# A change to a kernel

A Trainium2 kernel in Tile for eight cores. Each change is traced through the code before it is run; then its result is given, and at the end why.

## The inputs

From the reference program:

~~~python
kernel_name = 'mk_decoder_preln_d1_seqx_r8_3c7f6a'
~~~

The reference program's inputs, by name, type and shape, before any split over the cores:

~~~text
x: bfloat16 [64, 128, 128]
ctx_1024: bfloat16 [64, 77, 128]
L0_attn_Wq: bfloat16 [128, 128]
L0_attn_bq: bfloat16 [128]
L0_attn_Wk: bfloat16 [128, 128]
L0_attn_bk: bfloat16 [128]
L0_attn_Wv: bfloat16 [128, 128]
L0_attn_bv: bfloat16 [128]
L0_attn_Wo: bfloat16 [128, 128]
L0_attn_bo: bfloat16 [128]
L0_xattn_Wq: bfloat16 [16, 128, 8]
L0_xattn_bq: bfloat16 [16, 8]
L0_xattn_Wk: bfloat16 [16, 128, 8]
L0_xattn_bk: bfloat16 [16, 8]
L0_xattn_Wv: bfloat16 [16, 128, 8]
L0_xattn_bv: bfloat16 [16, 8]
L0_xattn_Wo: bfloat16 [128, 128]
L0_xattn_bo: bfloat16 [128]
L0_ffn_router_w: bfloat16 [128, 8]
L0_ffn_up_w: bfloat16 [7, 128, 512]
L0_ffn_gate_w: bfloat16 [7, 128, 512]
L0_ffn_down_w: bfloat16 [7, 512, 128]
L0_ffn_shared_up_w: bfloat16 [128, 512]
L0_ffn_shared_gate_w: bfloat16 [128, 512]
L0_ffn_shared_down_w: bfloat16 [512, 128]
~~~

## The kernel

This version passes the check below.

~~~python
import numpy as np
import ml_dtypes
import concourse.bass as bass
from concourse import mybir
from concourse.libnrt import get_dma_mask_from_physical, logical_to_physical_core_id, PhysicalAddress
BF = mybir.dt.bfloat16
F32 = mybir.dt.float32
I32 = mybir.dt.int32
U16 = mybir.dt.uint16
ACT = mybir.ActivationFunctionType
OP = mybir.AluOpType
AX = mybir.AxisListType
PSUM = bass.MemoryType.PSUM
ALL = ("core_a", "core_b", "hbm")
NB, S, D, H, DH, T = 8, 128, 128, 16, 8, 77
NE, HID = 8, 512
RW = 132
NOV = 7
SCALE = DH ** -0.5
SHIFT = 32.0
BOUND2 = ((74.0 + SHIFT) / SCALE) ** 2
def input_shard_spec():
    return {"x": (ALL, None, None), "ctx_1024": (ALL, None, None)}
def _consts():
    p = np.arange(128)
    d = p % 8
    ident = np.eye(128, dtype=np.float32)
    rot_t = np.zeros((128, 128), np.float32)
    for e in range(128):
        if e % 8 < 4:
            rot_t[e + 4, e] = -1.0
        else:
            rot_t[e - 4, e] = 1.0
    tri = np.triu(np.ones((128, 128), np.float32), 1)
    blk = (p[:, None] // 8 == p[None, :] // 8).astype(np.float32)
    cb = np.concatenate([ident, rot_t, tri, blk], 1).astype(ml_dtypes.bfloat16)
    inv = 1.0 / 10000.0 ** ((d % 4).astype(np.float32) / 4.0)
    ang = inv[:, None].astype(np.float32) * np.arange(128, dtype=np.float32)[None, :]
    hm = np.stack([(p % 32) // 8 == j for j in range(4)], 1).astype(np.float32)
    cf = np.concatenate([np.cos(ang), np.sin(ang), hm], 1).astype(np.float32)
    e8, s7 = np.arange(8.0), np.arange(7.0)
    rows = [1024 * e8, 8 - e8,
            np.tile(128 * (s7 + 1), (7, 1)).ravel(),
            (np.arange(7)[None, :] <= np.arange(6)[:, None]).ravel() * 1.0,
            np.repeat(s7, 6),
            128 * (1 + s7)]
    row = np.concatenate(rows)
    cr = np.concatenate([np.tile(row, (128, 1)), p[:, None] + 128.0 * e8[None, :]], 1).astype(np.float32)
    ci = np.tile(np.arange(1024, dtype=np.float16), (128, 1))
    return cb, cf, cr, ci
def kernel(tc, ins, outs):
    nc = tc.nc
    out = outs[0]
    cb_np, cf_np, cr_np, ci_np = _consts()
    NR = cr_np.shape[1]
    cb_d = nc.inline_tensor(cb_np, name="cst_b")
    cf_d = nc.inline_tensor(cf_np, name="cst_f")
    cr_d = nc.inline_tensor(cr_np, name="cst_r")
    ci_d = nc.inline_tensor(ci_np, name="cst_i")
    disp = nc.dram_tensor("disp", [NE * 1024, RW], U16)
    from contextlib import ExitStack
    with ExitStack() as es:
        cp = es.enter_context(tc.tile_pool(name="const", bufs=1))
        wk = es.enter_context(tc.tile_pool(name="work", bufs=2))
        x_sb = cp.tile([128, NB, D], BF, name="x_sb")
        xr = ins["x"][:, :, :].rearrange("b s d -> s b d")
        cb = cp.tile([128, 512], BF, name="cb")
        cf = cp.tile([128, 260], F32, name="cf")
        wq = cp.tile([128, 4, 128], BF, name="wq")
        brow = cp.tile([1, 8, 128], BF, name="brow")
        ctx_sb = cp.tile([T, NB, D], BF, name="ctx_sb")
        xw = cp.tile([128, 4, 128], BF, name="xw")
        rw = cp.tile([128, NE], BF, name="rw")
        upw = cp.tile([128, NE, HID], BF, name="upw")
        gtw = cp.tile([128, NE, HID], BF, name="gtw")
        dnw = cp.tile([128, NE, 4, D], BF, name="dnw")
        def row(eng, i, ap):
            eng.dma_start(brow[:, i], ap.rearrange("(o d) -> o d", o=1))
        crow = cp.tile([128, 2, 128], BF, name="crow")
        rrow = cp.tile([128, 4, 128], BF, name="rrow")
        nc.vector.memset(rrow[:], 0.0)
        ones256 = cp.tile([128, 256], BF, name="ones256")
        nc.vector.memset(ones256[:], 1.0)
        nc.vector.memset(crow[:], 0.0)
        nc.sync.dma_start(wq[:, 0], ins["L0_attn_Wq"][:, :])
        nc.scalar.dma_start(cb[:, 0:256], cb_d[:, 0:256])
        nc.sync.dma_start(x_sb[:, 0:2], xr[:, 0:2])
        nc.scalar.dma_start(wq[:, 1], ins["L0_attn_Wk"][:, :])
        nc.sync.dma_start(rrow[0:1, 2], ins["L0_attn_bq"][:].rearrange("(o d) -> o d", o=1))
        nc.scalar.dma_start(x_sb[:, 2:8], xr[:, 2:8])
        nc.sync.dma_start(rrow[0:1, 3], ins["L0_attn_bk"][:].rearrange("(o d) -> o d", o=1))
        nc.scalar.preload_act_table_set("natural_log_exp_and_others")
        nc.sync.dma_start(cf[:], cf_d[:, :])
        nc.sync.dma_start(cb[:, 256:512], cb_d[:, 256:512])
        nc.sync.dma_start(wq[:, 2], ins["L0_attn_Wv"][:, :])
        nc.sync.dma_start(wq[:, 3], ins["L0_attn_Wo"][:, :])
        nc.sync.dma_start(ctx_sb[:], ins["ctx_1024"][:, :, :].rearrange("b s d -> s b d"))
        row(nc.sync, 5, ins["L0_xattn_bk"][:, :].rearrange("h k -> (h k)"))
        row(nc.sync, 2, ins["L0_attn_bv"][:])
        nc.sync.dma_start(crow[1:2, 0], ins["L0_attn_bo"][:].rearrange("(o d) -> o d", o=1))
        for i, n in enumerate(["Wk", "Wv", "Wq"]):
            nc.gpsimd.dma_start(xw[:, (i + 1) % 3].rearrange("d (h k) -> d h k", h=H), ins["L0_xattn_" + n][:, :, :].rearrange("h d k -> d h k"))
        for i, n in ((4, "bq"), (6, "bv")):
            row(nc.sync, i, ins["L0_xattn_" + n][:, :].rearrange("h k -> (h k)"))
        nc.sync.dma_start(crow[1:2, 1], ins["L0_xattn_bo"][:].rearrange("(o d) -> o d", o=1))
        nc.sync.dma_start(xw[:, 3], ins["L0_xattn_Wo"][:, :])
        nc.sync.dma_start(rw[:], ins["L0_ffn_router_w"][:, :])
        cr = cp.tile([128, NR], F32, name="cr")
        nc.sync.dma_start(cr[:], cr_d[:, :])
        zz = cp.tile([128, 14 * RW], U16, name="zz")
        nc.gpsimd.memset(zz[:], 0)
        for i in range(4):
            nc.sync.dma_start(disp[i * 1792:(i + 1) * 1792, :].rearrange("(p j) c -> p (j c)", p=128), zz[:])
        nc.sync.dma_start(gtw[:, 7], ins["L0_ffn_shared_gate_w"][:, :])
        nc.sync.dma_start(upw[:, 7], ins["L0_ffn_shared_up_w"][:, :])
        nc.sync.dma_start(dnw[:, 7], ins["L0_ffn_shared_down_w"][:, :].rearrange("(c h) d -> h c d", h=128))
        nc.sync.dma_start(gtw[:, 0:7], ins["L0_ffn_gate_w"][:, :, :].rearrange("e d h -> d e h"))
        nc.sync.dma_start(upw[:, 0:7], ins["L0_ffn_up_w"][:, :, :].rearrange("e d h -> d e h"))
        for e in range(7):
            nc.sync.dma_start(dnw[:, e], ins["L0_ffn_down_w"][e, :, :].rearrange("(c h) d -> h c d", h=128))
        ci = cp.tile([128, 1024], mybir.dt.float16, name="ci")
        nc.sync.dma_start(ci[:], ci_d[:, :])
        ident, rot2, ones_r = cb[:, 0:128], cb[:, 0:256], ones256[:, 0:128]
        rot_t, tri = cb[:, 128:256], cb[:, 256:384]
        offs = np.cumsum([0, 8, 8, 49, 42, 42, 7, 8])
        c_reg, c_ramp, c_thr, c_le, c_s, c_row, c_tok = [cr[:, offs[i]:offs[i + 1]] for i in range(7)]
        csT, hm = cf[:, 0:256].rearrange("p (z s) -> p z s", z=2), cf[:, 256:260]
        blk = cb[:, 384:512]
        wT = cp.tile([128, 6, 128], BF, name="wT")
        bcol = cp.tile([128, 8], F32, name="bcol")
        bcb = cp.tile([128, 6], BF, name="bcb")
        x1 = cp.tile([128, NB, D], F32, name="x1")
        x2 = cp.tile([128, NB, D], F32, name="x2")
        yT = cp.tile([128, 3, NB * S], BF, name="yT")
        vm = cp.tile([128, NB, H, 9], BF, name="vm")
        kT = cp.tile([128, NB * S], BF, name="kT")
        qbd = cp.tile([128, 2, 4, NB * S], BF, name="qbd")
        ctxT = cp.tile([128, NB * T], BF, name="ctxT")
        kxT = cp.tile([128, NB * T], BF, name="kxT")
        vx = cp.tile([T, NB, H, 9], BF, name="vx")
        rls = cp.tile([128, 8, 2, H], F32, name="rls")
        warm = cp.tile([128, 128], BF, name="warm")
        nc.vector.memset(warm[:], 0.0)
        gb = cp.tile([128, 8], F32, name="gb")
        kxm = cp.tile([128, 1], F32, name="kxm")
        half = cp.tile([128, 2], F32, name="half")
        nc.gpsimd.memset(half[:], -0.5)
        eps = cp.tile([128, 1], F32, name="eps")
        nc.vector.memset(eps[:], 1e-5)
        nc.vector.memset(vm[:, :, :, 8:9], 1.0)
        nc.vector.memset(vx[:, :, :, 8:9], 1.0)
        stage = cp.tile([128, 8, NB * D], BF, name="stage")
        with tc.tile_pool(name="pt", bufs=1, space=PSUM) as pt, tc.tile_pool(name="spool", bufs=2, space=PSUM) as spool, \
                tc.tile_pool(name="opool", bufs=1, space=PSUM) as opool, tc.tile_pool(name="fpool", bufs=1, space=PSUM) as fpool, tc.tile_pool(name="ppool", bufs=8) as ppool, tc.tile_pool(name="hp", bufs=6) as hp:
            one11 = ones256[0:1, 0:1]
            def bias_cols(ps, lo, idx):
                for i, bi in enumerate(idx):
                    nc.tensor.matmul(ps[:, lo + i:lo + i + 1], brow[:, bi], one11, start=True, stop=True)
            def wprep_qk():
                wps = pt.tile([128, 512], F32, name="wps", tag="pa")
                nc.tensor.matmul(wps[:, 0:256], wq[:, 0], rot2, start=True, stop=True)
                nc.tensor.matmul(wps[:, 256:512], wq[:, 1], rot2, start=True, stop=True)
                fill(4)
                nc.scalar.copy(wT[:, 0:2].rearrange("p a b -> p (a b)"), wps[:, 0:256])
                nc.vector.tensor_copy(wT[:, 2:4].rearrange("p a b -> p (a b)"), wps[:, 256:512])
                b_ = rrow[0:1, 2:4].rearrange("p w (h z d) -> p (w h) z d", z=2, d=4)
                r_ = rrow[0:1, 0:2].rearrange("p w (h z d) -> p (w h) z d", z=2, d=4)
                nc.gpsimd.tensor_scalar(r_[:, :, 0], b_[:, :, 1], -1.0, 1.0, op0=OP.mult, op1=OP.mult)
                nc.gpsimd.tensor_copy(r_[:, :, 1], b_[:, :, 0])
            fpt = [fpool.tile([128, 512], F32, name="fp", tag="fp")]
            wtile = fpt[0][:, 384:512]
            def fill(n):
                for i in range(n):
                    nc.tensor.matmul(wtile, warm[:], warm[:], start=True, stop=True)
            def wprep_vo():
                wps = pt.tile([128, 512], F32, name="wps2", tag="pa")
                nc.tensor.matmul(wps[:, 0:128], wq[:, 2], ident, start=True, stop=True)
                nc.tensor.matmul(wps[:, 128:256], wq[:, 3], ident, start=True, stop=True)
                nc.scalar.copy(wT[:, 4:6].rearrange("p a b -> p (a b)"), wps[:, 0:256])
            def wprep_x1():
                bps = pt.tile([128, 512], F32, name="bps2", tag="pa")
                bias_cols(bps, 0, [4, 2, 6])
                late.append(lambda: nc.scalar.copy(bcol[:, 4:5], bps[:, 0:1]))
                late.append(lambda: nc.scalar.copy(bcb[:, 4:6], bps[:, 1:3]))
            def wprep_x2():
                bps = pt.tile([128, 512], F32, name="bps3", tag="pa")
                nc.tensor.matmul(bps[0:1, 0:128], bcb[:, 4:5], wT[:, 5], start=True, stop=True)
                nc.tensor.matmul(bps[0:1, 128:256], bcb[:, 5:6], xw[:, 3], start=True, stop=True)
                late.append(lambda: nc.scalar.copy(crow[0:1].rearrange("p a b -> p (a b)"), bps[0:1, 0:256]))
            def ln_stats(src, ps, fin=True):
                n = 2 * len(ps)
                mv = wk.tile([128, 6, 2], F32, name="mv", bufs=6)
                st = wk.tile([128, 6, 6], F32, name="st", bufs=4)
                for i in range(n):
                    nc.vector.bn_stats(st[:, i], src[:, 2 * ps[0] + i])
                for i in range(n):
                    nc.vector.bn_aggr(mv[:, i], st[:, i])
                rstd = wk.tile([128, 6], F32, name="rstd", bufs=6)
                if fin:
                    ln_rstd(mv, rstd, n)
                return mv, rstd
            def ln_parts(src, p):
                mv = wk.tile([128, 6, 2], F32, name="mv", bufs=6)
                st = wk.tile([128, 6, 6], F32, name="st", bufs=4)
                rstd = wk.tile([128, 6], F32, name="rstd", bufs=6)
                nc.vector.bn_stats(st[:, 0], src[:, 2 * p])
                return [lambda: nc.vector.bn_stats(st[:, 1], src[:, 2 * p + 1]), lambda: nc.vector.bn_aggr(mv[:, 0], st[:, 0]),
                        lambda: nc.vector.bn_aggr(mv[:, 1], st[:, 1])], (mv, rstd)
            def ln_rstd(mv, rstd, n=2):
                lv = wk.tile([128, 6], F32, name="lv", bufs=4)
                nc.scalar.activation(lv[:, 0:n], mv[:, 0:n, 1], ACT.Ln, bias=eps[:])
                nc.scalar.activation(rstd[:, 0:n], lv[:, 0:n], ACT.Exp, scale=-0.5)
            def ln_rstd_pool(mv, rstd):
                ve = wk.tile([128, 2], F32, name="ve", bufs=4)
                nc.gpsimd.tensor_scalar(ve[:], mv[:, 0:2, 1], 1e-5, 1.0, op0=OP.add, op1=OP.mult)
                nc.gpsimd.tensor_tensor(rstd[:, 0:2], ve[:], half[:], op=OP.pow)
            def ln_y(src, p, mv, rstd, o, eng, y=None):
                if y is None:
                    y = wk.tile([128, 2, D], BF, name="y", bufs=4)
                if eng == "pool":
                    nm = wk.tile([128, 2], F32, name="nm", bufs=4)
                    nc.gpsimd.tensor_scalar(nm[:], mv[:, o:o + 2, 0], -1.0, 1.0, op0=OP.mult, op1=OP.mult)
                for i in range(2):
                    if eng == "pool":
                        nc.gpsimd.tensor_scalar(y[:, i], src[:, 2 * p + i], nm[:, i:i + 1], rstd[:, o + i:o + i + 1], op0=OP.add, op1=OP.mult)
                    else:
                        nc.vector.tensor_scalar(y[:, i], src[:, 2 * p + i], mv[:, o + i, 0:1], rstd[:, o + i:o + i + 1], op0=OP.subtract, op1=OP.mult)
                return y
            def ln_tp(y, eng):
                tp = pt.tile([128, 512], BF, name="tp", tag="pa" if eng == "act" else "pd")
                for i in range(2):
                    nc.tensor.transpose(tp[:, i * 128:(i + 1) * 128], y[:, i, 0:D], ident)
                return tp
            late = []
            def flush():
                for f in late:
                    f()
                del late[:]
            def ln_t(y, p, ph, eng):
                tp = ln_tp(y, eng)
                dst = yT[:, ph, p * 256:(p + 1) * 256]
                if eng == "act":
                    late.append(lambda: nc.scalar.copy(dst, tp[:, 0:256]))
                else:
                    nc.vector.tensor_copy(dst, tp[:, 0:256])
            def masks(ph, p, qr, hv, npool=0):
                for j in range(4):
                    qo = qbd[:, ph, j, p * 256:(p + 1) * 256]
                    if j < npool:
                        nc.gpsimd.tensor_scalar(qo, qr[:], hv[:, j:j + 1], 1.0, op0=OP.mult, op1=OP.mult)
                    else:
                        nc.vector.tensor_scalar(qo, qr[:], hv[:, j:j + 1], None, op0=OP.mult)
            def square(sq, src, eng):
                eng.tensor_tensor(sq, src, src, op=OP.mult)
            def guard(ph, p, qr, sq, npool=0, between=()):
                n = 2 - ph
                np_ = pt.tile([128, n, 256], F32, name="n2", tag="pd")
                nc.tensor.matmul(np_[:].rearrange("p a q -> p (a q)"), blk, sq[:, 0:n].rearrange("p a q -> p (a q)"), start=True, stop=True)
                mq = wk.tile([128, 2], F32, name="mq", bufs=3)
                nc.vector.tensor_reduce(mq[:, 0:n], np_[:], axis=AX.X, op=OP.max)
                fs = list(between)
                if fs:
                    fs.pop(0)()
                g_ = gb[:, 4 * ph + p:4 * ph + p + 1]
                nc.vector.tensor_tensor(g_, mq[:, 0:1], kxm[:] if ph else mq[:, 1:2], op=OP.mult)
                if fs:
                    fs.pop(0)()
                hv = wk.tile([128, 4], F32, name="hv", bufs=3)
                nc.vector.scalar_tensor_tensor(hv[:], g_.to_broadcast([128, 4]), BOUND2, hm, op0=OP.is_le, op1=OP.mult)
                if fs:
                    fs.pop(0)()
                masks(ph, p, qr, hv, npool)
            def proj(p, w, tag="pd"):
                ps = slice(p * 256, (p + 1) * 256)
                qp = pt.tile([128, 2, 256], F32, name="qp", tag=tag)
                for z in range(2):
                    nc.tensor.matmul(qp[:, z], rrow[:, w if z else 2 + w], ones256[:], start=True, stop=False)
                    nc.tensor.matmul(qp[:, z], wT[:, 2 * w + z], yT[:, 0, ps], start=False, stop=True)
                return qp
            def rope(p, w, qp, dst):
                tt = wk.tile([128, 2, 256], BF, name="tt", bufs=4)
                nc.vector.tensor_tensor(tt[:].rearrange("p z (b s) -> p z b s", b=2), qp[:].rearrange("p z (b s) -> p z b s", b=2),
                                        csT.unsqueeze(2).to_broadcast([128, 2, 2, 128]), op=OP.mult)
                nc.vector.tensor_tensor(dst, tt[:, 0], tt[:, 1], op=OP.add)
            def query(p):
                return wk.tile([128, 256], BF, name="qr", bufs=4), wk.tile([128, 2, 256], BF, name="sq", bufs=4)
            def keys(p):
                return kT[:, p * 256:(p + 1) * 256]
            def prep_v(p):
                vp = pt.tile([128, 2, 128], F32, name="vp", tag="pa")
                for i in range(2):
                    nc.tensor.matmul(vp[:, i], yT[:, 0, (2 * p + i) * 128:(2 * p + i + 1) * 128], wT[:, 4], start=True, stop=True)
                late.append(lambda: nc.scalar.copy(vm[:, 2 * p:2 * p + 2, :, 0:8].rearrange("p b h d -> p (b h) d"), vp[:].rearrange("p b (h d) -> p (b h) d", h=H)))
            def xproj(p, qr):
                qp = pt.tile([128, 256], F32, name="xqp", tag="pd")
                nc.tensor.matmul(qp[:], xw[:, 0], yT[:, 1, p * 256:(p + 1) * 256], start=True, stop=True)
                nc.vector.tensor_scalar(qr[:], qp[:], bcol[:, 4:5], None, op0=OP.add)
            def ctx_s():
                prep["sqk"] = wk.tile([128, NB * T], BF, name="sqk", bufs=1)
                prep["mk"] = wk.tile([128, 2], F32, name="mk", bufs=1)
                square(prep["sqk"][:], kxT[:], nc.vector)
            def ctx_n(g):
                np_ = pt.tile([128, 512], F32, name="n2k", tag="pd")
                nc.tensor.matmul(np_[:, 0:4 * T], blk, prep["sqk"][:, g * 4 * T:(g + 1) * 4 * T], start=True, stop=True)
                mk = prep["mk"]
                nc.vector.tensor_reduce(mk[:, g:g + 1], np_[:, 0:4 * T], axis=AX.X, op=OP.max)
                if g == 1:
                    nc.vector.tensor_tensor(kxm[:], mk[:, 0:1], mk[:, 1:2], op=OP.max)
            def ctx_t():
                tp = pt.tile([128, 640], BF, name="ctp", tag="pa")
                for b in range(NB):
                    nc.tensor.transpose(tp[:, b * 80:b * 80 + T], ctx_sb[:, b], ident[0:T, 0:T])
                late.append(lambda: nc.scalar.copy(ctxT[:].rearrange("p (b t) -> p b t", b=8), tp[:].rearrange("p (b t) -> p b t", b=8)[:, :, 0:T]))
            def ctx_k(g):
                n4 = 4 * T
                kp = pt.tile([128, 512], F32, name="ckp", tag="pa")
                if g == 0:
                    bias_cols(kp, 400, [5])
                nc.tensor.matmul(kp[:, 0:n4], xw[:, 1], ctxT[:, g * n4:(g + 1) * n4], start=True, stop=True)
                if g == 0:
                    late.append(lambda: nc.scalar.copy(bcol[:, 5:6], kp[:, 400:401]))
                late.append(lambda: nc.scalar.activation(kxT[:, g * n4:(g + 1) * n4], kp[:, 0:n4], ACT.Identity, bias=bcol[:, 5:6]))
            def ctx_v(g):
                vp = pt.tile([128, 4, 128], F32, name="cvp", tag="pa")
                for b in range(4):
                    nc.tensor.matmul(vp[0:T, b], ctxT[:, (4 * g + b) * T:(4 * g + b + 1) * T], xw[:, 2], start=True, stop=True)
                late.append(lambda: nc.scalar.copy(vx[:, 4 * g:4 * g + 4, :, 0:8].rearrange("p b h d -> p (b h) d"), vp[0:T].rearrange("p b (h d) -> p (b h) d", h=H)))
            cfg = [(kT, vm, 128, x_sb, x1), (kxT, vx, T, x1, x2)]
            pbs, sps, fps = {}, {}, {}
            def score(t, k):
                ph, p = divmod(t, 4)
                kt, nk = cfg[ph][0], cfg[ph][2]
                b = 2 * p + k // 2
                sp = sps[t, k] = spool.tile([128, 2, 4, 128], F32, name="sp", tag="sp")
                for gg in range(2):
                    g = 2 * (k % 2) + gg
                    nc.tensor.matmul(sp[0:nk, gg], kt[32 * g:32 * g + 32, b * nk:(b + 1) * nk],
                                     qbd[32 * g:32 * g + 32, ph, :, b * 128:(b + 1) * 128], start=True, stop=True)
            def expo(t, k):
                ph, p = divmod(t, 4)
                nk = cfg[ph][2]
                if k % 2 == 0:
                    pbs[t, k // 2] = ppool.tile([128, H, 128], BF, name="pb")
                sp = sps.pop((t, k))
                pq = pbs[t, k // 2][0:nk, 8 * (k % 2):8 * (k % 2) + 8]
                nc.scalar.activation(pq.rearrange("p h q -> p (h q)"), sp[0:nk].rearrange("p a h q -> p (a h q)"), ACT.Exp, scale=SCALE, bias=-SHIFT)
                if ph == 0:
                    nc.gpsimd.affine_select(pq, pq, pattern=[[0, 8], [1, 128]], compare_op=OP.is_ge, fill=0.0, base=0, channel_multiplier=-1)
            def av(t, bi):
                ph, p = divmod(t, 4)
                vt, nk = cfg[ph][1:3]
                if bi == 0:
                    fps[t, 0] = opool.tile([128, 2, H, 9], F32, name="ol", tag="ol")
                pb = pbs.pop((t, bi))
                for h in range(H):
                    nc.tensor.matmul(fps[t, 0][:, bi, h], pb[0:nk, h], vt[:, 2 * p + bi, h], start=True, stop=True)
            def norm(t):
                ol = fps.pop((t, 0))
                rl = rls[:, t]
                nc.vector.reciprocal(rl, ol[:, :, :, 8])
                on = fps[t, 1] = wk.tile([128, 2, H, 8], BF, name="on", bufs=3)
                nc.vector.tensor_tensor(on[:], ol[:, :, :, 0:8], rl.unsqueeze(3).to_broadcast([128, 2, H, 8]), op=OP.mult)
            def otr(t, act=False):
                on = fps.pop((t, 1))
                fp = fps[t, 2] = fpt[0]
                tp = fp[:, 0:128].bitcast(BF)
                for bi in range(2):
                    nc.tensor.transpose(tp[:, bi * 128:(bi + 1) * 128], on[:, bi].rearrange("p h d -> p (h d)"), ident)
                oT = fps[t, 3] = wk.tile([128, 256], BF, name="oT", bufs=3)
                (nc.scalar.copy if act else nc.vector.tensor_copy)(oT[:], tp[:, 0:256])
            def wout(t):
                ph, p = divmod(t, 4)
                fp, oT = fps.pop((t, 2)), fps.pop((t, 3))
                wo = wT[:, 5] if ph == 0 else xw[:, 3]
                res, dst = cfg[ph][3:]
                yp = fp[:, 128:384].rearrange("p (b d) -> p b d", b=2)
                for bi in range(2):
                    nc.tensor.matmul(yp[:, bi], ones_r, crow[:, ph], start=True, stop=False)
                    nc.tensor.matmul(yp[:, bi], oT[:, bi * 128:(bi + 1) * 128], wo, start=False, stop=True)
                nc.vector.tensor_tensor(dst[:, 2 * p:2 * p + 2], yp, res[:, 2 * p:2 * p + 2], op=OP.add)
            oh = cp.tile([128, NB, NE], BF, name="oh")
            yext = []
            for p in range(4):
                ye_ = cp.tile([128, 2, RW], BF, name=f"yext{p}")
                yext.append(ye_)
            scat = []
            def router(p, tag="pd"):
                lp = pt.tile([128, 2, 2, NE], F32, name="lp", tag=tag)
                mx, m2, sm, pr = [wk.tile([128, 2], F32, name=n) for n in ("mx", "m2", "sm", "pr")]
                lm, ex, rr, ps = [wk.tile([128, 2, NE], F32, name=n) for n in ("lm", "ex", "rr", "ps")]
                sl = wk.tile([128, 2], I32, name="sl")
                ohp = oh[:, 2 * p:2 * p + 2]
                pos = lp[:, 1]
                wide = lambda v: v[:].unsqueeze(2).to_broadcast([128, 2, NE])
                def r0():
                    for i in range(2):
                        b = 2 * p + i
                        nc.tensor.matmul(lp[:, 0, i], yT[:, 2, b * 128:(b + 1) * 128], rw[:], start=True, stop=True)
                    nc.vector.tensor_reduce(mx[:], lp[:, 0], axis=AX.X, op=OP.max)
                def r1():
                    nc.vector.tensor_tensor(lm[:], lp[:, 0], wide(mx), op=OP.subtract)
                    nc.scalar.activation(ex[:], lm[:], ACT.Exp)
                def r2():
                    nc.vector.scalar_tensor_tensor(rr[:], lm[:], 0.0, c_ramp.unsqueeze(1).to_broadcast([128, 2, NE]), op0=OP.is_ge, op1=OP.mult)
                def r3():
                    nc.vector.tensor_reduce(m2[:], rr[:], axis=AX.X, op=OP.max)
                def r4():
                    nc.vector.tensor_tensor(ohp, rr[:], wide(m2), op=OP.is_equal)
                    nc.tensor.matmul(pos.rearrange("p i e -> p (i e)"), tri, ohp.rearrange("p i e -> p (i e)"), start=True, stop=False, skip_group_check=True)
                    for j in range(2 * p):
                        nc.tensor.matmul(pos, ones_r, oh[:, j:j + 1].to_broadcast([128, 2, NE]), start=False, stop=False, skip_group_check=True)
                    nc.tensor.matmul(pos[:, 1], ones_r, oh[:, 2 * p], start=False, stop=True, skip_group_check=True)
                def e3():
                    nc.vector.tensor_reduce(sm[:], ex[:], axis=AX.X, op=OP.add)
                def e4():
                    nc.vector.reciprocal(pr[:], sm[:])
                def e5():
                    nc.vector.tensor_single_scalar(yext[p][:].bitcast(F32)[:, :, 64], pr[:], 2.0, op=OP.mult)
                def p0():
                    nc.vector.tensor_tensor(ps[:], pos, c_reg.unsqueeze(1).to_broadcast([128, 2, NE]), op=OP.add)
                def p1():
                    nc.vector.tensor_tensor(ps[:], ps[:], ohp, op=OP.mult)
                def p2():
                    with nc.allow_low_precision("row indices below 8192 are exact"):
                        nc.vector.tensor_reduce(sl[:], ps[:], axis=AX.X, op=OP.add)
                def sc():
                    for i in range(2):
                        ins_ = nc.gpsimd.indirect_dma_start(out=disp[:, :], out_offset=bass.IndirectOffsetOnAxis(ap=sl[:, i:i + 1], axis=0),
                                                            in_=yext[p][:, i].bitcast(U16), in_offset=None)
                        for prev in scat:
                            tc.declare_no_dep(ins_.ins, prev.ins, reason="the rows of distinct tokens are distinct")
                        scat.append(ins_)
                return [r0, r1, r2, r3, r4, e3, p0, e4, p1, e5, p2, sc]
            def run(fs):
                for f in fs:
                    f()
            hs = {}
            def hidden_mm(g, c):
                gs = slice(g * 512, (g + 1) * 512)
                if (4 * g + c) % 3 == 2:
                    gp, up = [pt.tile([128, 512], F32, name="gu_" + t_, tag=t_) for t_ in ("pa", "pd")]
                else:
                    gu = spool.tile([128, 2, 512], F32, name="gu", tag="sp")
                    gp, up = gu[:, 0], gu[:, 1]
                nc.tensor.matmul(gp[:, 0:512], gtw[:, 7, c * 128:(c + 1) * 128], yT[:, 2, gs], start=True, stop=True)
                nc.tensor.matmul(up[:, 0:512], upw[:, 7, c * 128:(c + 1) * 128], yT[:, 2, gs], start=True, stop=True)
                sg = hp.tile([128, 512], BF, name="sg")
                nc.scalar.activation(sg[:], gp[:, 0:512], ACT.Silu)
                hs[g, c] = up, sg
            def hidden_hd(g, c):
                up, sg = hs[g, c]
                hd = hs[g, c] = hp.tile([128, 512], BF, name="hd", bufs=14)
                nc.vector.tensor_tensor(hd[:], up[:, 0:512], sg[:], op=OP.mult)
            def residual(q):
                xb = hs[q] = hp.tile([128, 2, 128], BF, name="xb", bufs=4)
                nc.gpsimd.tensor_copy(xb[:], x2[:, 2 * q:2 * q + 2])
            def down(g):
                a = hs["acc", g] = fpool.tile([128, 4, 128], F32, name="acc1", tag="fp") if g else opool.tile([128, 4, 128], F32, name="acc0", tag="ol")
                for i in range(4):
                    o = 256 * (i // 2) + i % 2
                    for c in range(4):
                        nc.tensor.matmul(a[:, i], hs[g, c][:, o:o + 255:2], dnw[:, 7, c], start=(c == 0 and i == 0), stop=False, skip_group_check=True)
                for q in (2 * g, 2 * g + 1):
                    for bi in range(2):
                        for j in range(2):
                            nc.tensor.matmul(a[64 * bi:64 * bi + 64, (q % 2) * 2 + j], ident[:, j:128:2], hs[q][:, bi], start=False, stop=False, skip_group_check=True)
            def check():
                rf = rls[:].rearrange("p t b h -> p (t b h)")
                ok = cp.tile([128, 264], BF, name="ok")
                okp = cp.tile([128, 1], BF, name="okp")
                def c0():
                    nc.vector.tensor_single_scalar(ok[:, 256:264], gb[:], BOUND2, op=OP.is_le)
                    nc.vector.tensor_single_scalar(ok[:, 0:256], rf, 1e-36, op=OP.is_ge)
                def c1():
                    nc.vector.scalar_tensor_tensor(ok[:, 0:256], rf, 1e30, ok[:, 0:256], op0=OP.is_le, op1=OP.mult)
                def c2():
                    nc.vector.tensor_reduce(okp[:], ok[:], axis=AX.X, op=OP.min)
                def c3():
                    okn = pt.tile([1, 1], F32, name="okn", tag="pd")
                    nc.tensor.matmul(okn[:], okp[:], ones256[:, 0:1], start=True, stop=True)
                    nc.vector.tensor_copy(flag[:], okn[:])
                return [c0, c1, c2, c3]
            flag = cp.tile([1, 1], I32, name="flag")
            def plan(between=(), tag="pd"):
                fs = list(between)
                def gap():
                    if fs:
                        fs.pop(0)()
                tot = pt.tile([128, NE], F32, name="tot", tag=tag)
                for i in range(NB):
                    nc.tensor.matmul(tot[:], ones_r, oh[:, i], start=(i == 0), stop=(i == NB - 1))
                sc = wk.tile([1, 8, 64], F32, name="sc", bufs=1)
                NT = sc[:, 1, 0:7]
                nc.vector.tensor_tensor(sc[:, 0, 0:49].rearrange("o (e k) -> o e k", k=7), tot[0:1, 0:7].unsqueeze(2).to_broadcast([1, 7, 7]),
                                        c_thr[0:1].rearrange("o (e k) -> o e k", k=7), op=OP.is_gt)
                gap()
                nc.vector.tensor_reduce(NT, sc[:, 0, 0:49].rearrange("o (e k) -> o e k", k=7), axis=AX.X, op=OP.add)
                gap()
                nc.vector.tensor_tensor(sc[:, 2, 0:42].rearrange("o (e f) -> o e f", f=7), NT.unsqueeze(1).to_broadcast([1, 6, 7]),
                                        c_le[0:1].rearrange("o (e f) -> o e f", f=7), op=OP.mult)
                nc.vector.tensor_reduce(sc[:, 3, 0:6], sc[:, 2, 0:42].rearrange("o (e f) -> o e f", f=7), axis=AX.X, op=OP.add)
                gap()
                ind = sc[:, 4, 0:42].rearrange("o (s e) -> o s e", e=6)
                nc.vector.tensor_tensor(ind, sc[:, 3, 0:6].unsqueeze(1).to_broadcast([1, 7, 6]), c_s[0:1].rearrange("o (s e) -> o s e", e=6), op=OP.is_le)
                nc.vector.tensor_reduce(sc[:, 5, 0:7], ind, axis=AX.X, op=OP.add)
                gap()
                nc.vector.tensor_tensor(sc[:, 6, 0:42].rearrange("o (s e) -> o s e", e=6), ind, NT[:, 0:6].unsqueeze(1).to_broadcast([1, 7, 6]), op=OP.mult)
                nc.vector.tensor_reduce(sc[:, 7, 0:7], sc[:, 6, 0:42].rearrange("o (s e) -> o s e", e=6), axis=AX.X, op=OP.add)
                gap()
                dyn = wk.tile([1, 2, 8], I32, name="dyn", bufs=1)
                nc.vector.tensor_single_scalar(dyn[:, 0, 0:7], sc[:, 5, 0:7], 512.0, op=OP.mult)
                nc.vector.scalar_tensor_tensor(sc[:, 7, 8:15], sc[:, 7, 0:7], -128.0, c_row[0:1], op0=OP.mult, op1=OP.add)
                nc.vector.scalar_tensor_tensor(dyn[:, 1, 0:7], sc[:, 5, 0:7], 1024.0, sc[:, 7, 8:15], op0=OP.mult, op1=OP.add)
                while fs:
                    gap()
                return dyn
            def slow_scores(t, bi):
                ph, p = divmod(t, 4)
                kt, nk = cfg[ph][0], cfg[ph][2]
                b = 2 * p + bi
                pb = pbs[t, bi] = ppool.tile([128, H, 128], BF, name="pb")
                for g in range(4):
                    sp = spool.tile([128, 2, 4, 128], F32, name="sp", tag="sp")
                    for j in range(4):
                        nc.tensor.matmul(sp[:, 0, j, 0:nk], qbd[32 * g:32 * g + 32, ph, j, b * 128:(b + 1) * 128],
                                         kt[32 * g:32 * g + 32, b * nk:(b + 1) * nk], start=True, stop=True)
                    ss = wk.tile([128, 4, 128], F32, name="ss")
                    nc.vector.tensor_copy(ss[:, :, 0:nk], sp[:, 0, :, 0:nk])
                    if ph == 0:
                        nc.gpsimd.affine_select(ss[:], ss[:], pattern=[[0, 4], [-1, 128]], compare_op=OP.is_ge, fill=-3.0e38, base=0, channel_multiplier=1)
                    smx = wk.tile([128, 4], F32, name="smx")
                    nc.vector.tensor_reduce(smx[:], ss[:, :, 0:nk], axis=AX.X, op=OP.max)
                    nc.vector.tensor_tensor(ss[:, :, 0:nk], ss[:, :, 0:nk], smx[:].unsqueeze(2).to_broadcast([128, 4, nk]), op=OP.subtract)
                    pn = wk.tile([128, 4, 128], BF, name="pn")
                    nc.scalar.activation(pn[:, :, 0:nk], ss[:, :, 0:nk], ACT.Exp, scale=SCALE)
                    tq = spool.tile([128, 2, 4, 128], F32, name="sp", tag="sp")
                    tb = tq[:, 0].rearrange("p a b -> p (a b)").bitcast(BF)
                    for j in range(4):
                        nc.tensor.transpose(tb[0:nk, j * 128:(j + 1) * 128], pn[:, j, 0:nk], ident)
                    nc.vector.tensor_copy(pb[0:nk, 4 * g:4 * g + 4].rearrange("p h q -> p (h q)"), tb[0:nk, 0:512])
            def slow():
                for i in range(4):
                    nc.sync.dma_start(disp[i * 1792:(i + 1) * 1792, :].rearrange("(p j) c -> p (j c)", p=128), zz[:])
                del scat[:]
                hs.clear()
                fpt[0] = fpool.tile([128, 512], F32, name="fp", tag="fp")
                for t in range(8):
                    ph, p = divmod(t, 4)
                    qr, _ = query(p)
                    if ph == 0:
                        rope(p, 0, proj(p, 0), qr[:])
                    else:
                        mv, rs = ln_stats(x1, [p])
                        ln_t(ln_y(x1, p, mv, rs, 0, "dve"), p, 1, "dve")
                        xproj(p, qr)
                    masks(ph, p, qr, hm)
                    for bi in range(2):
                        slow_scores(t, bi)
                        av(t, bi)
                    norm(t)
                    otr(t)
                    wout(t)
                for p in range(4):
                    mv, rs = ln_stats(x2, [p])
                    ln_y(x2, p, mv, rs, 0, "dve", yext[p][:, :, 0:D])
                    ln_t(yext[p], p, 2, "dve")
                    run(router(p))
            E_ = mybir.EngineType
            with tc.manual_schedule(engines={E_.PE, E_.Activation, E_.DVE, E_.Pool}):
                lnx, prep, ys = {}, {}, {}
                def prep_q(p, act=False):
                    qp = proj(p, 0)
                    prep[p] = qr, sq = query(p)
                    if act:
                        nc.scalar.square(sq[:, 0], qp[:, 0])
                    rope(p, 0, qp, qr[:])
                    if not act:
                        square(sq[:, 0], qr[:], nc.vector)
                def prep_k(p, act=False):
                    kp = proj(p, 1, "pa" if act else "pd")
                    if act:
                        nc.scalar.square(prep[p][1][:, 1], kp[:, 0])
                    rope(p, 1, kp, keys(p))
                    if not act:
                        square(prep[p][1][:, 1], keys(p), nc.vector)
                fill(26)
                mv0, rs0 = ln_stats(x_sb, [0])
                wprep_qk()
                y0 = ln_y(x_sb, 0, mv0, rs0, 0, "dve")
                ln_t(y0, 0, 0, "act")
                flush()
                mv3, rs3 = ln_stats(x_sb, [1, 2, 3])
                fill(4)
                prep_q(0, True)
                prep_k(0, True)
                for q in (1, 2, 3):
                    ys[q] = ln_y(x_sb, q, mv3, rs3, 2 * q - 2, "pool")
                guard(0, 0, *prep[0], 0)
                ln_t(ys.pop(1), 1, 0, "act")
                flush()
                wprep_vo()
                prep_q(1)
                prep_v(0)
                flush()
                score(0, 0)
                FILL = [2, 2, 2, 2, 0, 0, 0, 0]
                side = {(0, 0): lambda: ln_t(ys.pop(2), 2, 0, "act"), (0, 1): lambda: prep_v(1), (0, 2): lambda: ln_t(ys.pop(3), 3, 0, "act"),
                        (0, 3): wprep_x1, (1, 0): wprep_x2, (1, 1): ctx_t, (1, 2): lambda: ctx_k(0), (1, 3): lambda: ctx_k(1),
                        (2, 0): lambda: prep_v(2), (2, 2): lambda: ctx_v(0), (2, 3): lambda: ctx_v(1), (3, 0): lambda: prep_v(3)}
                prepare = {(0, 0): lambda: prep_k(1), (0, 1): lambda: guard(0, 1, *prep[1]), (0, 2): lambda: prep_q(2), (0, 3): lambda: prep_k(2),
                           (1, 0): lambda: guard(0, 2, *prep[2]), (1, 2): lambda: prep_q(3), (1, 3): lambda: prep_k(3), (2, 0): lambda: guard(0, 3, *prep[3]),
                           (2, 1): ctx_s, (2, 2): lambda: ctx_n(0), (2, 3): lambda: ctx_n(1)}
                def beat(t, k):
                    expo(t, k)
                    flush()
                    if (t, k) != (7, 3):
                        score(*divmod(4 * t + k + 1, 4))
                def extra(t, k):
                    for d in (side, prepare):
                        if (t, k) in d:
                            d[t, k]()
                for t in range(8):
                    beat(t, 0)
                    if 3 <= t < 7:
                        prep[t + 1] = qr, sq = query(t - 3)
                        xproj(t - 3, qr)
                        square(sq[:, 0], qr[:], nc.vector)
                    if t >= 2:
                        wout(t - 2)
                        src, q = (x1, t - 2) if t < 6 else (x2, t - 6)
                        if t < 3 or t == 7:
                            lnx[t - 2] = ln_stats(src, [q], False)
                        else:
                            between, lnx[t - 2] = ln_parts(src, q)
                    extra(t, 0)
                    beat(t, 1)
                    if 3 <= t < 7:
                        guard(1, t - 3, *prep[t + 1], between=between)
                    if t > 0:
                        av(t - 1, 0)
                    extra(t, 1)
                    if t == 7:
                        r0 = router(0)
                        run(r0[0:2])
                    fill(FILL[t])
                    beat(t, 2)
                    if t >= 2:
                        (ln_rstd if t < 5 or t == 7 else ln_rstd_pool)(*lnx[t - 2])
                        ys[t - 2] = ln_y(src, q, lnx[t - 2][0], lnx[t - 2][1], 0, "pool",
                                         yext[q][:, :, 0:D] if t >= 6 else None)
                    if t == 7:
                        run(r0[2:])
                    if t > 0:
                        av(t - 1, 1)
                        norm(t - 1)
                    extra(t, 2)
                    fill(FILL[t])
                    beat(t, 3)
                    if t > 0:
                        otr(t - 1)
                    if 2 <= t < 7:
                        ln_t(ys.pop(t - 2), q, 1 if t < 6 else 2, "dve")
                    extra(t, 3)
                    if t >= 4:
                        nc.gpsimd.memset(stage[:, 2 * t - 8:2 * t - 6].rearrange("p r f -> p (r f)").bitcast(F32), 0.0)
                    if t == 4:
                        for p in range(4):
                            nc.gpsimd.tensor_copy(yext[p][:].bitcast(F32)[:, :, 65:66], c_tok[:, 2 * p:2 * p + 2].unsqueeze(2))
                av(7, 0)
                av(7, 1)
                norm(7)
                ln_t(yext[1], 1, 2, "act")
                flush()
                wout(6)
                otr(7, True)
                l2 = ln_stats(x2, [2], False)
                r1 = router(1)
                run(r1[0:4])
                wout(7)
                ln_rstd(*l2)
                ln_y(x2, 2, *l2, 0, "pool", yext[2][:, :, 0:D])
                run(r1[4:7])
                l3 = ln_stats(x2, [3], False)
                run(r1[7:])
                ln_t(yext[2], 2, 2, "act")
                flush()
                ln_rstd(*l3)
                r2 = router(2)
                run(r2[0:2])
                ln_y(x2, 3, *l3, 0, "dve", yext[3][:, :, 0:D])
                run(r2[2:4])
                ln_t(yext[3], 3, 2, "act")
                flush()
                run(r2[4:7])
                r3 = router(3, "pa")
                run(r3[0:1])
                for a, b in zip(r2[7:], r3[1:]):
                    run([b, a])
                nc.scalar.preload_act_table_set("silu_and_others")
                fill(6)
                for c in (0, 1):
                    hidden_mm(0, c)
                run(r3[len(r2) - 6:])
                for q in range(4):
                    residual(q)
                order = [(g, c) for g in range(2) for c in range(4)]
                def piece(k):
                    if k + 2 < 8:
                        hidden_mm(*order[k + 2])
                    hidden_hd(*order[k])
                dyn = plan([lambda k=k: piece(k) for k in range(6)] + [lambda: (down(0), piece(6)), lambda: piece(7)])
            fin = cp.tile([128, NB, D], BF, name="fin")
            ye = cp.tile([128, 14, RW], U16, name="ye")
            yet = cp.tile([128, 14, 128], BF, name="yet")
            def experts(dyn, aside=()):
                aside = list(aside)
                nc.sync.dma_start(ye[:, 0:7], disp[0:7168, :].rearrange("(e r p) c -> r p e c", e=7, p=128)[0])
                ex_off = []
                for k, (eng, et) in enumerate([(nc.sync, mybir.EngineType.SP), (nc.scalar, mybir.EngineType.Activation)]):
                    lo, hi = [(0, 7), (7, 7)][k]
                    if lo == hi:
                        continue
                    _, rb = nc.values_load_multi_w_load_instructions(dyn[0:1, 1, lo:hi], engines=[et], min_val=0, max_val=7040)
                    for s_ in range(lo, hi):
                        eng.dma_start(ye[:, 7 + s_], disp[bass.ds(rb[s_ - lo], 128), :])
                gw, uw, dw = [w[:].rearrange(r) for w, r in ((gtw, "p e h -> p (e h)"), (upw, "p e h -> p (e h)"), (dnw, "p e c d -> p (e c d)"))]
                tiles = {}
                def slots(lo, hi):
                    tp = pt.tile([128, 512], BF, name="tpe", tag="pa")
                    for s_ in range(lo, hi):
                        nc.tensor.transpose(tp[:, (s_ - lo) * 128:(s_ - lo + 1) * 128], ye[:, s_].bitcast(BF)[:, 0:128], ident)
                    nc.scalar.copy(yet[:, lo:hi].rearrange("p s q -> p (s q)"), tp[:, 0:(hi - lo) * 128])
                def weights(s_):
                    if s_ < 7:
                        return lambda m, c: m[:, s_ * 512 + c * 128:s_ * 512 + (c + 1) * 128]
                    return lambda m, c: m[:, bass.ds(ex_off[s_ - 7] + c * 128, 128)]
                def tile_hidden(s_):
                    w = weights(s_)
                    pm = hp.tile([128, 1024], BF, name="pm", bufs=5)
                    nc.vector.tensor_scalar(pm[:], ci[:], ye[:, s_].bitcast(F32)[:, 65:66], None, op0=OP.is_equal)
                    gu = spool.tile([128, 2, 512], F32, name="gu", tag="sp")
                    for c in range(4):
                        nc.tensor.matmul(gu[:, 0, c * 128:(c + 1) * 128], w(gw, c), yet[:, s_], start=True, stop=True)
                    for c in range(4):
                        nc.tensor.matmul(gu[:, 1, c * 128:(c + 1) * 128], w(uw, c), yet[:, s_], start=True, stop=True)
                    sg = hp.tile([128, 512], BF, name="sg")
                    nc.scalar.activation(sg[:], gu[:, 0], ACT.Silu)
                    hd = hp.tile([128, 512], BF, name="hd", bufs=14)
                    nc.vector.tensor_tensor(hd[:], gu[:, 1], sg[:], op=OP.mult)
                    tiles[s_] = [w, pm, hd]
                def tile_down(s_):
                    w, pm, hd = tiles[s_]
                    rp = pt.tile([128, 512], F32, name="rp", tag=("pd", "pa")[s_ % 2])
                    for c in range(4):
                        nc.tensor.matmul(rp[:, 0:128], hd[:, c * 128:(c + 1) * 128], w(dw, c), start=(c == 0), stop=(c == 3))
                    rs_ = hp.tile([128, 128], BF, name="rs")
                    nc.scalar.activation(rs_[:], rp[:, 0:128], ACT.Copy, scale=ye[:, s_].bitcast(F32)[:, 64:65])
                    tiles[s_].append(rs_)
                def combine(s_):
                    _, pm, _, rs_ = tiles.pop(s_)
                    for i in range(NB):
                        o = 256 * (i // 2) + i % 2
                        nc.tensor.matmul(hs["acc", i // 4][:, i % 4], pm[:, o:o + 255:2], rs_[:], start=False, stop=(s_ == 13), skip_group_check=True)
                with tc.manual_schedule(engines={E_.PE, E_.Activation, E_.DVE, E_.Pool}):
                    for g in range(2):
                        for c in range(4):
                            if (g, c) not in hs:
                                hidden_mm(g, c)
                                hidden_hd(g, c)
                        for q in (2 * g, 2 * g + 1):
                            if q not in hs:
                                residual(q)
                    slots(0, 4)
                    slots(4, 7)
                    for g in range(2):
                        if ("acc", g) not in hs:
                            down(g)
                    for s_ in range(14 + 3):
                        if s_ < 14:
                            tile_hidden(s_)
                        if 0 <= s_ - 2 < 14:
                            tile_down(s_ - 2)
                        if s_ >= 7 and aside:
                            aside.pop(0)()
                        if s_ == 5:
                            ex_off.extend(nc.values_load_multi_w_load_instructions(dyn[0:1, 0, 0:7], engines=[mybir.EngineType.PE], min_val=0, max_val=6 * 512)[1])
                        if s_ in (4, 5):
                            slots(*((7, 11), (11, 14))[s_ - 4])
                        if s_ >= 3:
                            combine(s_ - 3)
                    for g in range(2):
                        nc.scalar.copy(fin[:, g * 4:(g + 1) * 4], hs["acc", g][:])
            experts(dyn, check())
            good = nc.values_load(flag[0:1, 0:1], min_val=0, max_val=128)
            with tc.If(good < 128, preferred_fallthrough_block=False):
                slow()
                dyn = plan()
                experts(dyn)
        ov = out[:, :, :].rearrange("(r b) s d -> r (b s d)", r=8).rearrange("r (a q f) -> q r a f", a=4, q=128)
        finv = fin[:].rearrange("p (a j) d -> p a (j d)", j=2)
        stv = stage[:].rearrange("p r (a f) -> p r a f", a=4)
        with tc.collective(replica_groups=[list(range(8))], shared_outs=[stage[:]], sems=2) as cc:
            for arm in tc.SwitchCoreId([E_.Pool, E_.SP, E_.Activation], n=128):
                rank = arm.logical % 8
                base = arm.logical - rank
                tgt = logical_to_physical_core_id(base, arm.node_id_4)
                if rank == 0:
                    nc.scalar.dma_start(ov[:, 0], finv)
                    tot = 0
                    for r in range(1, 8):
                        src = logical_to_physical_core_id(base + r, arm.node_id_4)
                        tot += bin(get_dma_mask_from_physical(src, tgt)).count("1")
                    cc.wait_entry_barrier(synchronizes=[stage[:]])
                    for g in range(2):
                        cc.wait_inc(cc.sems[g], tot, acquire=[stv[:, :, 2 * g:2 * g + 2]])
                        for a in (2 * g, 2 * g + 1):
                            (nc.sync, nc.scalar)[a % 2].dma_start(ov[:, 1:8, a], stv[:, 1:8, a])
                else:
                    ta = PhysicalAddress.from_phys(tgt)
                    for g in range(2):
                        cc.remote_dma(stv[:, rank, 2 * g:2 * g + 2], finv[:, 2 * g:2 * g + 2], remote_sem=cc.sems[g], pid=ta.pnc, routing_id=ta.rid,
                                      dma_engine_mask=get_dma_mask_from_physical(int(arm) % 128, tgt))
~~~

## The check

Each version is built for the chip and then run in the instruction-level simulator with its race detector on. The run must end, and the outputs must be finite and agree with the reference within bounds. A version can fail by a data race, a semaphore race, a deadlock, NaN or inf, wrong values, a read of memory that it has not written, or a refusal by the build. The simulator fills memory that was never written with NaN and refuses most reads of bytes that still belong to an earlier tile. Tile gives a tile its slot at its first write; tiles of one tag take their slots in the order in which the code first writes them, while other ready work may be reordered; a deadlock over slots is found when the kernel is built.

## Change 1, to the kernel above

~~~diff
--- before.py
+++ after.py
@@ -691,16 +691,16 @@
                 run(r2[2:4])
                 ln_t(yext[3], 3, 2, "act")
                 flush()
-                run(r2[4:7])
+                run(r2[4:6])
                 r3 = router(3, "pa")
                 run(r3[0:1])
-                for a, b in zip(r2[7:], r3[1:]):
-                    run([b, a])
+                run(r2[6:9] + r3[1:2] + r2[9:])
+                run(r3[2:6])
                 nc.scalar.preload_act_table_set("silu_and_others")
                 fill(6)
                 for c in (0, 1):
                     hidden_mm(0, c)
-                run(r3[len(r2) - 6:])
+                run(r3[6:])
                 for q in range(4):
                     residual(q)
                 order = [(g, c) for g in range(2) for c in range(4)]
@@ -708,13 +708,18 @@
                     if k + 2 < 8:
                         hidden_mm(*order[k + 2])
                     hidden_hd(*order[k])
-                dyn = plan([lambda k=k: piece(k) for k in range(6)] + [lambda: (down(0), piece(6)), lambda: piece(7)])
+                for k in range(8):
+                    piece(k)
+                    if k == 6:
+                        down(0)
+                dyn = plan()
             fin = cp.tile([128, NB, D], BF, name="fin")
             ye = cp.tile([128, 14, RW], U16, name="ye")
             yet = cp.tile([128, 14, 128], BF, name="yet")
             def experts(dyn, aside=()):
                 aside = list(aside)
-                nc.sync.dma_start(ye[:, 0:7], disp[0:7168, :].rearrange("(e r p) c -> r p e c", e=7, p=128)[0])
+                for lo, hi in ((0, 3), (3, 7)):
+                    nc.sync.dma_start(ye[:, lo:hi], disp[0:7168, :].rearrange("(e r p) c -> r p e c", e=7, p=128)[0, :, lo:hi])
                 ex_off = []
                 for k, (eng, et) in enumerate([(nc.sync, mybir.EngineType.SP), (nc.scalar, mybir.EngineType.Activation)]):
                     lo, hi = [(0, 7), (7, 7)][k]
@@ -770,14 +775,15 @@
                         for q in (2 * g, 2 * g + 1):
                             if q not in hs:
                                 residual(q)
-                    slots(0, 4)
-                    slots(4, 7)
-                    for g in range(2):
-                        if ("acc", g) not in hs:
-                            down(g)
+                    slots(0, 3)
+                    slots(3, 7)
                     for s_ in range(14 + 3):
                         if s_ < 14:
                             tile_hidden(s_)
+                        if s_ == 1:
+                            for g in range(2):
+                                if ("acc", g) not in hs:
+                                    down(g)
                         if 0 <= s_ - 2 < 14:
                             tile_down(s_ - 2)
                         if s_ >= 7 and aside:
~~~

### Trace

1. The hunks, in order.
 - Router tail: `run(r2[4:7])` becomes `run(r2[4:6])`. The `zip` loop becomes `run(r2[6:9] + r3[1:2] + r2[9:])` and `run(r3[2:6])`. `run(r3[len(r2) - 6:])` becomes `run(r3[6:])`. This touches `lp` (tags `pd`, `pa`), the `work` tiles (bufs 2), `oh`, `yext` and the scatters.
 - Pieces: the eight `piece` calls and `down(0)` leave `plan`'s gaps and run before it. This touches `sp`, `pa`, `pd`, `ol`, `sg`, `hd`, and `tot` (tag `pd`).
 - `ye` load: one DMA becomes two, for slots 0:3 and 3:7.
 - `slots(0, 4)`, `slots(4, 7)` become `slots(0, 3)`, `slots(3, 7)`. `down` for a missing accumulator moves to `s_ == 1`, after `tile_hidden(1)`.

2. Does every router function still run once? The list is `[r0, r1, r2, r3, r4, e3, p0, e4, p1, e5, p2, sc]`, indices 0 to 11. Router 2 ran 0:4 earlier. It now runs 4,5 then 6,7,8 then 9,10,11. Router 3 runs 0, then 1, then 2..5, then 6..11. The old zip had five pairs, so it took router 3 through index 5, and `len(r2) - 6` was 6. The sets are equal.

3. Does each function follow its producers?
 - Router 2: `r4` writes `ohp` and the `pos` matmuls; `p0` (index 6) reads `pos`; `e4` reads `sm` from `e3` (index 5); `p1` needs `p0`. Then `e5` fills `yext[2]` column 64, `p2` makes `sl`, and `sc` reads both.
 - Router 3: `r1` (index 1) writes `lm` and `ex`; `r2`, `r3`, `r4`, `e3` follow, then `p0`..`sc`. Its `r4` reads `oh[:, j:j + 1]` for j = 0..5 and `oh[:, 6]`. Blocks 0..5 come from routers 0 to 2, whose `r4` calls were issued before; block 6 is part of its own `ohp`.
 No function reads ahead of its writer.

4. Can a slot be taken while its tenant still has readers to come?
 - The work tiles have two slots per tag. Router 3's `mx` takes router 1's slot, and router 1 finished with `run(r1[7:])`. Router 2's tiles sit in the other slot.
 - Router 2's `lp` is in `pd` and its last reader is `p0`. Router 3's `lp` is in `pa`, after the `tp` of `ln_t(yext[3], 3, 2, "act")`, which `flush()` has copied out. No `pd` tile is allocated between router 2's `r0` and its `p0`.
 - `r0` of router 3 now precedes router 2's `p0`, but they are in different banks.
 Slots hold.

5. Could router 3's accumulation into `pos` be harmed? `r0` writes `lp[:, 0]`, and `r4`'s first matmul has `start=True` in the same bank. The Trainium skill's page "PSUM — Partial Sum Buffer" says that `first_mm` clears the bits of the bank and leaves the data. Nothing accumulates onto `lp[:, 0]` afterwards, and its last reader `r1` is issued before `r4` anyway. Harmless.

6. Activation table: `preload_act_table_set("silu_and_others")` should follow the last `Exp`, or the table set is switched more often than needed. The last one is router 3's `r1`, in the combined run. `r3[2:6]` contains no activation function. The order is right.

7. Pieces by hand. `hidden_mm` 0 and 1 take the two `sp` slots while `lp` of router 3 is still live in `pa`. Then `run(r3[6:])` reads `pos`.
 - `piece(0)`: index 2 satisfies `% 3 == 2` and takes `pa` and `pd`, both drained; then `hd` 0.
 - `piece(1)`: mm 3 takes the `sp` slot freed by `hd` 0; then `hd` 1.
 - `piece(2)`: mm 4 takes the other `sp` slot; then `hd` 2.
 - `piece(3)`: mm 5 takes `pa`/`pd`, freed by `hd` 2 and its Silu; then `hd` 3.
 - `piece(4)`: mm 6 after `hd` 3. `piece(5)`: mm 7 after `hd` 4; then `hd` 5.
 - `piece(6)`: `hd` 6, then `down(0)`. `piece(7)`: `hd` 7.
 Every waited release belongs to an instruction already issued, so the build finds no slot cycle here.

8. `down(0)` reads `hs[0, 0..3]`, made by pieces 0..3, and `hs[0]`, `hs[1]`, made by `residual`. Its tile takes `ol`, last read by `norm(7)`. On PE it still comes after mm 7. Ready.

9. `plan()` with no gaps: `fs` is empty, so `gap()` does nothing and `while fs` ends at once. `tot` takes `pd` after mm 5's `up`, whose reader `hd` 5 is issued. All of `oh` is written by then. The chain from `tot` to `dyn` is unchanged, and `dyn` is returned before `experts(dyn, check())`. The outer loop variable `k` is not captured: `piece` takes its own parameter. Only timing differs.

10. Does the `ye` split name the same rows? 7168 = 7·8·128, so r = 8. Indexing `[0, :, lo:hi]` on `r p e c` gives p, e in lo..hi, c: shapes [128, 3, 132] and [128, 4, 132], matching `ye[:, 0:3]` and `ye[:, 3:7]`. Rows are e·1024 + p as before. The innermost run of 132 is contiguous and partitions stay in dim 0. Both read `disp`, which the zeroing DMAs and eight scatters write. `declare_no_dep` is applied only between pairs of scatters, so both loads still depend on them as reads of a tracked tensor. In the slow path the zeroing of `disp` must follow both loads, and that is also a tracked overlap. The bytes and order are covered.

11. `slots(0, 3)`: three transposes fill `tp[:, 0:384]`, and the copy reads exactly 384 columns into `yet[:, 0:3]`. `slots(3, 7)`: four fill 512 BF columns, 1024 bytes, one bank; `yet[:, 3:7]` follows. The later calls 7:11 and 11:14 complete 14. No unwritten column is copied.

12. Is late `down(1)` safe on the fast path? `hd` has 14 slots. Eight hidden tiles plus `tile_hidden(0)` and `(1)` make ten before `down(1)`. The fifteenth, at `s_ == 6`, reuses the slot of `hs[0, 0]`, read by `down(0)`; the nineteenth, at `s_ == 10`, reuses that of `hs[1, 0]`, long read. `acc1` takes `fp`; its previous tile's last access is `fill(6)`, since the expert phase issues no fill. `gu` for `s_` 0 and 1 needs the `sp` slots of mm 6 and 7, released by `hd` 6 and 7. No cycle.

13. Does `combine` meet an accumulator not yet begun? `combine(0)` runs at `s_ == 3`, and `down` at `s_ == 1`, on the same PE queue. The page "TensorE: Matmul & The Clock Gate" states that MATMULs start and complete in program order. So `down`'s `start=True` lands first and the later `start=False` matmuls add. `hs["acc", 1]` also exists in Python by then.

14. Slow path: `hs.clear()` forces all eight hidden tiles, four `xb` (bufs 4) and both downs at `s_ == 1`. That is again ten `hd` tiles in this call; previous tenants are consumed. `pm` has at most four live of five. `ol` was drained by slow's `norm(7)`, and `fp` by its last `wout`. Sound too.

15. Weighing: no fault was followed to a failure. The riskiest new access is the delayed first write of `acc1`; the order of `if s_ == 1` against `if s_ >= 3: combine(s_ - 3)`, with 14 `hd` slots, closes it. The forecast is a pass, with slight doubt left for unseen dependency handling of the second `disp` load.

Verdict before the run: it passes the check (chance of passing: 93 in 100).

### Result

The version passed the check.

## Why change 1 passed

A near version read memory that it had not written, or went out of bounds:

~~~text
concourse.bass_interp.WorkerFailure: Worker process crashed during simulation: 1 (exit code 1), 2 (exit code 1), 3 (exit code 1), 4 (exit code 1), 5 (exit code 1), 6 (exit code 1), 7 (exit code 1), 8 (exit code 1)
Worker 1 raised RuntimeError: Attempt to read data for sbuf tensor pr_1333 (id: 201) accessed memory that's potentially conflicting with
- pr_1148 (line 389, id: 167)
(The other workers' errors are in this exception's `raised`, and on stderr.)
~~~

From that version to this one:

~~~diff
--- before.py
+++ after.py
@@ -695,5 +695,5 @@
                 r3 = router(3, "pa")
                 run(r3[0:1])
-                run([r2[6], r3[1], r2[8], r2[9], r2[7], r2[10], r2[11]])
+                run(r2[6:9] + r3[1:2] + r2[9:])
                 run(r3[2:6])
                 nc.scalar.preload_act_table_set("silu_and_others")
~~~

The easiest break was the hand-made order of router 2's tail. Its list is `[r0, r1, r2, r3, r4, e3, p0, e4, p1, e5, p2, sc]`. `e4` makes the first write of `pr`, by `nc.vector.reciprocal(pr[:], sm[:])`, and `e5` reads it to fill column 64 of `yext[p]`. In `run(r2[6:9] + r3[1:2] + r2[9:])` the slice `6:9` is `p0`, `e4`, `p1`, and `e5` comes only in `r2[9:]`, so the writer precedes the reader.

The near version ran `r2[6], r3[1], r2[8], r2[9], r2[7]`: `e5` before `e4`, with all else printed the same. Its message reports a read of `pr_1333` conflicting with `pr_1148`. `pr` is a `work` tile with `bufs=2`, so router 2 shares a slot with router 0; likely `pr_1333` is router 2's tile and `pr_1148` router 0's. The message names tiles, not routers. The rule comes from the check's statement: a tile gets its slot at its first write, and most reads of bytes still belonging to an earlier tile are refused.

The delayed `down` is also in order: it runs at `s_ == 1`, and `combine(0)` at `s_ == 3`. What a chip does with this version is not run.

The trace in hindsight. The forecast was right. Step 3 decided it, but incompletely: it follows `sm` from `e3` to `e4`, then writes "Then `e5` fills `yext[2]` column 64" without saying that `e5` reads `pr` from `e4`, the one edge the near version broke. Its closing sentence "No function reads ahead of its writer" covers that edge in general terms. Step 15 named the delayed `acc1` as the riskiest access, while the near run shows `pr` was the fragile spot. Step 10 rested on Tile's handling of `disp` dependencies, which is not printed; the passing run settles that doubt for the split load in the check.

To carry over. When a list of router functions is resliced or interleaved by index, expand the indices to names and check each small work tile's first write (here `pr` in `e4`) against its first read (`e5`).
